# A change to a kernel

A Trainium2 kernel in raw Bass. Each change is traced through the code before it is run; then its result is given, and at the end why.

## The inputs

The reference program's inputs, by name, type and shape:

~~~text
dense_ctx: float32 [2048, 16]
ids: int32 [2048, 39]
tbl_0: float32 [125000, 16]
tbl_1: float32 [125000, 16]
tbl_2: float32 [125000, 16]
tbl_3: float32 [125000, 16]
tbl_4: float32 [1250, 16]
tbl_5: float32 [125000, 16]
tbl_6: float32 [1250, 16]
tbl_7: float32 [1000, 16]
tbl_8: float32 [1000, 16]
tbl_9: float32 [12500, 16]
tbl_10: float32 [125000, 16]
tbl_11: float32 [12500, 16]
tbl_12: float32 [1000, 16]
tbl_13: float32 [1250, 16]
tbl_14: float32 [1000, 16]
tbl_15: float32 [125000, 16]
tbl_16: float32 [1000, 16]
tbl_17: float32 [1250, 16]
tbl_18: float32 [12500, 16]
tbl_19: float32 [1250, 16]
tbl_20: float32 [1250, 16]
tbl_21: float32 [125000, 16]
tbl_22: float32 [12500, 16]
tbl_23: float32 [1000, 16]
tbl_24: float32 [125000, 16]
tbl_25: float32 [125000, 16]
tbl_26: float32 [12500, 16]
tbl_27: float32 [1250, 16]
tbl_28: float32 [1250, 16]
tbl_29: float32 [1000, 16]
tbl_30: float32 [125000, 16]
tbl_31: float32 [1000, 16]
tbl_32: float32 [1250, 16]
tbl_33: float32 [125000, 16]
tbl_34: float32 [1000, 16]
tbl_35: float32 [1000, 16]
tbl_36: float32 [1250, 16]
tbl_37: float32 [125000, 16]
tbl_38: float32 [1250, 16]
W_top1: float32 [272, 512]
b_top1: float32 [512]
W_top2: float32 [512, 256]
b_top2: float32 [256]
W_top3: float32 [256, 1]
L0_rec_W0: float32 [1521, 128]
L0_rec_W1: float32 [2496, 128]
L0_rec_W2: float32 [2496, 128]
L0_rec_b0: float32 [128]
L0_rec_b1: float32 [128]
L0_rec_b2: float32 [128]
~~~

## The kernel

This version passes the check below.

~~~python
from contextlib import ExitStack
from functools import partial
import numpy as np
import concourse.bass as bass
from concourse import mybir
F32 = mybir.dt.float32
F32R = mybir.dt.float32r
I32 = mybir.dt.int32
ALU = mybir.AluOpType
ACT = mybir.ActivationFunctionType
AX = mybir.AxisListType
P = 128
BATCH = 2048
FIELDS = 39
DIM = 16
TILES = BATCH // P
DB = 4
BPT = DIM // DB
BLOCKS = TILES * BPT
COLS = DB * P
LAYER = 128
HIDDEN = LAYER // 2
DELTAS = 3
OFFSETS = FIELDS // 2 + 1
K0 = -(-OFFSETS // DELTAS)
ROWS0 = FIELDS * DELTAS
FQ = 4
GB = 32
KF = -(-FIELDS // FQ)
NG = HIDDEN // GB
XROWS = FIELDS + K0 * DELTAS - 1
PAIR = 2
SG = KF // PAIR
KINDS = ("N" * -(-K0 // PAIR), "PNDPDPPNPN", "PNDPDPPNPN")
SLOTS = tuple(len(k) for k in KINDS)
WHOLE_W = [(layer, i) for layer in (1, 2) for i in range(SLOTS[layer]) if KINDS[layer][i] == "N"]
SPLIT_W = [(layer, i) for layer in (1, 2) for i in range(SLOTS[layer]) if KINDS[layer][i] != "N"]
N_RING = 8
RAW_RING = 2
P_RING = 4
D_RING = 4
GATHERS = (11, 10, 10, 8)
SCR = 4
XC = 2
READ0_AFTER, READ1_AFTER = (7,9,9), (7,9,9)
READ_X_AFTER = 7
DENSE = 16
H1, H2 = 512, 256
M1, M2 = H1 // P, H2 // P
CHUNKS = BATCH // COLS
assert SLOTS[1] == SLOTS[2] == NG * SG and KF % PAIR == 0 and BPT == 4 and SCR == BPT
assert sum(GATHERS) == FIELDS
def slots_before(kinds, layer, m, i=0):
    s0, s1, s2 = (sum(k in kinds for k in KINDS[n]) for n in range(3))
    within = sum(k in kinds for k in KINDS[layer][:i])
    peeled = isinstance(m, int)
    step = s0 + s1 + s2
    first = 2 * s0 + s1
    last = first + step * (BLOCKS - 2)
    if layer == 0:
        return (m * s0 if peeled and m < 2 else m * step + (first - 2 * step)) + within
    if layer == 1:
        if peeled and m in (0, BLOCKS - 1):
            return (2 * s0 if m == 0 else last) + within
        return m * step + (first - step + s0 + within)
    if peeled and m >= BLOCKS - 2:
        return last + s1 + (m - (BLOCKS - 2)) * s2 + within
    return m * step + (first + s0 + s1 + within)
for _kinds, _ring, _size in (("N", N_RING, 1), ("P", RAW_RING, 1), ("P", P_RING, 1), ("D", D_RING, PAIR)):
    assert BPT * _size * sum(k in _kinds for ks in KINDS for k in ks) % _ring == 0
def vector_order(layer):
    tiles = [(i, k) for i in range(SLOTS[layer]) if KINDS[layer][i] == "D" for k in range(PAIR)]
    order, open_tile = [], None
    for i in range(SLOTS[layer]):
        if KINDS[layer][i] == "D":
            continue
        order.append(("slot", i))
        if open_tile:
            order.append(("rest", *open_tile))
            open_tile = None
        if tiles and tiles[0][0] <= i + 1:
            open_tile = tiles.pop(0)
            order.append(("mult", *open_tile))
    if open_tile:
        order.append(("rest", *open_tile))
    assert not tiles and order[-1] == ("slot", SLOTS[layer] - 1)
    return order
def group_index(layer, m):
    peeled = isinstance(m, int)
    if layer == 0:
        return m if peeled and m < 2 else m * 3 - 3
    if layer == 1:
        if peeled and m == 0:
            return 2
        return 3 * m if peeled and m == BLOCKS - 1 else m * 3 + 1
    if peeled and m >= BLOCKS - 2:
        return 3 * (BLOCKS - 1) + 1 + (m - (BLOCKS - 2))
    return m * 3 + 5
def build(nc, ids, tables, dense_t, w0a, w0b, w_whole, w_split, b_cin, wt1, bt1, wt2, bt2, wt3, y):
    with ExitStack() as ctx:
        def sb(name, shape, dt=F32):
            return ctx.enter_context(nc.sbuf_tensor(name, shape, dt))
        def ps(name, shape):
            return ctx.enter_context(nc.psum_tensor(name, shape, F32))
        def sem(name):
            return ctx.enter_context(nc.semaphore(name))
        x_scratch = nc.dram_tensor("x_scratch", (SCR, XROWS, COLS), F32)
        z_scratch = nc.dram_tensor("z_scratch", (2, P, BATCH), F32)
        ids_tile = sb("ids_tile", [P, FIELDS], I32)
        emb = sb("emb", [P, FIELDS * DIM])
        emb_rep = sb("emb_rep", [P, DIM, ROWS0])
        ident = sb("ident", [P, P])
        x_t = sb("x_t", [ROWS0, COLS])
        x_shift = sb("x_shift", [P, K0, COLS])
        x_copy = sb("x_copy", [P, XC, KF, COLS])
        prod = sb("prod", [P, N_RING + RAW_RING, PAIR, COLS])
        p_hi = sb("p_hi", [P, P_RING, PAIR, COLS], F32R)
        p_lo = sb("p_lo", [P, P_RING, PAIR, COLS], F32R)
        d_hi = sb("d_hi", [P, D_RING, COLS], F32R)
        d_lo = sb("d_lo", [P, D_RING, COLS], F32R)
        w0_sb = sb("w0_sb", [ROWS0, K0, LAYER])
        w_sb = sb("w_sb", [P, len(WHOLE_W), PAIR, LAYER])
        w_hi = sb("w_hi", [P, len(SPLIT_W), PAIR, LAYER], F32R)
        w_lo = sb("w_lo", [P, len(SPLIT_W), PAIR, LAYER], F32R)
        w_staged = x_copy[:, 1, :, :].rearrange("p k c -> p (k c)")[:, 0:len(SPLIT_W) * PAIR * LAYER]
        b_sb = sb("b_sb", [P, 3])
        direct01 = sb("direct01", [P, 2, COLS])
        direct2 = sb("direct2", [P, COLS])
        part01 = sb("part01", [P, BPT, P])
        part2 = sb("part2", [P, BPT, P])
        z01 = sb("z01", [P, P])
        z2 = sb("z2", [P, P])
        bt1_sb = sb("bt1_sb", [P, M1])
        bt2_sb = sb("bt2_sb", [P, M2])
        wt3_sb = sb("wt3_sb", [P, M2])
        z_all = x_copy[:, 0, 0:2 * CHUNKS, :].rearrange("p (k c) n -> p k c n", k=2)
        h1 = x_copy[:, 1, 0:2 * M1, :].rearrange("p (a m) n -> p a m n", a=2)
        h2 = prod[:, 0:2, :, :]
        y_sb = prod[0:1, 2:4, :, :].rearrange("p a b n -> p (a b) n")
        shift_flat = x_shift[:, :, :].rearrange("p k n -> p (k n)")
        wt1_z = shift_flat[:, 0:2 * H1].rearrange("p (k n) -> p k n", k=2)
        wt1_d = shift_flat[0:DENSE, 2 * H1:3 * H1]
        dense_sb = shift_flat[0:DENSE, 3 * H1:3 * H1 + BATCH]
        wt2_sb = emb_rep[:, :, :].rearrange("p d f -> p (d f)")[:, 0:M1 * H2].rearrange("p (k n) -> p k n", k=M1)
        x_rep = ps("x_rep", [ROWS0, COLS])
        hid = [ps(f"hid{layer}", [P, NG, COLS]) for layer in (1, 2)]
        acc = ps("acc", [P, 2, COLS])
        stage = ps("stage", [P, COLS])
        ids_loaded = sem("ids_loaded")
        w_loaded = sem("w_loaded")
        mlp_w_loaded = sem("mlp_w_loaded")
        w0_summed = sem("w0_summed")
        w_rounded = sem("w_rounded")
        w_parted = sem("w_parted")
        ident_zeroed = sem("ident_zeroed")
        ident_ready = sem("ident_ready")
        gathers_begun = sem("gathers_begun")
        gathered = sem("gathered")
        emb_copied = sem("emb_copied")
        transposed = sem("transposed")
        x_t_ready = sem("x_t_ready")
        scratch_written = sem("scratch_written")
        shift_loaded = sem("shift_loaded")
        copy_loaded = [sem(f"copy_loaded{i}") for i in range(SG)]
        prod_ready = sem("prod_ready")
        whole_used = sem("whole_used")
        hi_ready = sem("hi_ready")
        lo_ready = sem("lo_ready")
        split_used = sem("split_used")
        tile_staged = sem("tile_staged")
        tile_hi = sem("tile_hi")
        tile_lo = sem("tile_lo")
        tile_used = sem("tile_used")
        group_read = sem("group_read")
        hidden_ready = [sem(f"hidden_ready{layer}") for layer in (1, 2)]
        reduced = sem("reduced")
        parts01 = sem("parts01")
        parts2 = sem("parts2")
        z01_ready = sem("z01_ready")
        z2_ready = sem("z2_ready")
        z_written = sem("z_written")
        z_loaded = sem("z_loaded")
        last_z_loaded = sem("last_z_loaded")
        mlp1_done = sem("mlp1_done")
        mlp2_done = sem("mlp2_done")
        mlp3_done = sem("mlp3_done")
        h1_ready = sem("h1_ready")
        h2_ready = sem("h2_ready")
        y_ready = sem("y_ready")
        y_written = sem("y_written")
        block = ctx.enter_context(nc.Block())
        def prod_at(layer, r, i):
            if KINDS[layer][i] == "N":
                return slots_before("N", layer, r, i) % N_RING
            return N_RING + slots_before("P", layer, r, i) % RAW_RING
        def wait_multiplied(eng, layer, m, slot):
            if KINDS[layer][slot] == "D":
                eng.wait_ge(tile_staged, slots_before("D", layer, m, slot + 1) * PAIR)
            else:
                eng.wait_ge(prod_ready, slots_before("NP", layer, m, slot + 1))
        def wait_contracted(eng, layer, m, slot):
            kind = KINDS[layer][slot]
            before = slots_before(kind, layer, m, slot + 1)
            if kind == "D":
                eng.wait_ge(tile_used, before * PAIR)
            else:
                eng.wait_ge(split_used if kind == "P" else whole_used, before)
        def steps(eng, body):
            for r in range(BPT):
                body(r, r)
            with eng.Fori(1, TILES - 1) as t:
                for j in range(BPT):
                    body(t * BPT + j, 2 * BPT + j)
            for r in range(BLOCKS - BPT, BLOCKS):
                body(r, r)
        @block.sync
        def _(sp):
            def load_ids(t):
                if isinstance(t, int):
                    first = t * FIELDS
                else:
                    first = sp.snap(t * FIELDS)
                if not (isinstance(t, int) and t == 0):
                    sp.wait_ge(gathered, t * (16 * FIELDS))
                sp.dma_start(ids_tile[:, :], ids[:, bass.ds(first, FIELDS)]).then_inc(ids_loaded, 16)
            load_ids(0)
            sp.dma_start(w0_sb[:, :, :], w0a).then_inc(w_loaded, 16)
            sp.dma_start(prod[0:ROWS0, 0:2, :, :].rearrange("p a b c -> p (a b c)")[:, 0:K0 * LAYER],
                         w0b).then_inc(w_loaded, 16)
            sp.dma_start(b_sb[:, :], b_cin).then_inc(w_loaded, 16)
            sp.dma_start(w_staged, w_split).then_inc(w_loaded, 16)
            sp.dma_start(w_sb[:, :, :, :].rearrange("p a b c -> p (a b c)"), w_whole).then_inc(w_loaded, 16)
            sp.dma_start(bt1_sb[:, :], bt1).then_inc(mlp_w_loaded, 16)
            sp.dma_start(bt2_sb[:, :], bt2).then_inc(mlp_w_loaded, 16)
            sp.dma_start(wt3_sb[:, :], wt3).then_inc(mlp_w_loaded, 16)
            def load_shift(m, r):
                slot = r % SCR
                sp.wait_ge(x_t_ready, m + 1)
                sp.dma_start(x_scratch.ap()[slot, 0:FIELDS, :],
                             x_t[0:ROWS0:DELTAS, :]).then_inc(scratch_written, 16)
                sp.dma_start(x_scratch.ap()[slot, FIELDS:XROWS, :],
                             x_t[0:(XROWS - FIELDS) * DELTAS:DELTAS, :]).then_inc(scratch_written, 16)
                sp.wait_ge(scratch_written, m * 32 + 32)
                if r >= 1:
                    wait_multiplied(sp, 0, m - 1, SLOTS[0] - 1)
                for k in range(K0):
                    src = bass.AP(tensor=x_scratch, offset=(slot * XROWS + k * DELTAS) * COLS,
                                  ap=[[COLS, FIELDS], [COLS, DELTAS], [1, COLS]])
                    sp.dma_start(x_shift[0:ROWS0, k, :], src).then_inc(shift_loaded, 16)
            def load_copies(m, r):
                if r == 1:
                    sp.wait_ge(w_parted, 1)
                for i in range(SG):
                    if r >= XC:
                        wait_multiplied(sp, 2, m - XC, SLOTS[2] - SG + i)
                    for q in range(FQ):
                        src = bass.AP(tensor=x_scratch, offset=((r % SCR) * XROWS + i * PAIR * FQ + q) * COLS,
                                      ap=[[0, GB], [FQ * COLS, PAIR], [1, COLS]])
                        sp.dma_start(x_copy[q * GB:(q + 1) * GB, r % XC, i * PAIR:(i + 1) * PAIR, :],
                                     src).then_inc(copy_loaded[i], 16)
            def write_z(t):
                first = t * P if isinstance(t, int) else sp.snap(t * P)
                sp.wait_ge(z01_ready, t + 1)
                sp.wait_ge(z2_ready, t + 1)
                for k, z in enumerate((z01, z2)):
                    sp.dma_start(z_scratch.ap()[k, :, bass.ds(first, P)], z[:, :]).then_inc(z_written, 16)
            load_ids(1)
            load_shift(0, 0)
            load_shift(1, 1)
            load_copies(0, 0)
            def step(n, r, t):
                if r % BPT == 2 and r < BLOCKS - 2 * BPT:
                    load_ids(t + 2)
                if r < BLOCKS - 2:
                    load_shift(n + 2, r + 2)
                if r < BLOCKS - 1:
                    load_copies(n + 1, r + 1)
                if r >= BPT and r % BPT == 2:
                    write_z(t - 1)
            for r in range(BPT):
                step(r, r, 0)
            with sp.Fori(1, TILES - 2) as t:
                for j in range(BPT):
                    step(t * BPT + j, 2 * BPT + j, t)
            for r in range(BLOCKS - 2 * BPT, BLOCKS):
                step(r, r, r // BPT)
            wait_multiplied(sp, 0, BLOCKS - 1, SLOTS[0] - 1)
            sp.wait_ge(transposed, BLOCKS)
            sp.dma_start(wt1_z, wt1[0:2 * P, :].rearrange("(k p) n -> p k n", p=P)).then_inc(mlp_w_loaded, 16)
            sp.dma_start(wt1_d, wt1[2 * P:2 * P + DENSE, :]).then_inc(mlp_w_loaded, 16)
            sp.dma_start(wt2_sb, wt2.rearrange("(k p) n -> p k n", p=P)).then_inc(mlp_w_loaded, 16)
            sp.dma_start(dense_sb, dense_t).then_inc(mlp_w_loaded, 16)
            for i in range(SLOTS[2]):
                wait_multiplied(sp, 2, BLOCKS - 2, i)
            sp.wait_ge(z_written, 32 * (TILES - 1))
            done = (CHUNKS - 1) * COLS
            for k in range(2):
                sp.dma_start(z_all[:, k, 0:CHUNKS - 1, :], z_scratch.ap()[k, :, 0:done]).then_inc(z_loaded, 16)
            write_z(TILES - 1)
            sp.wait_ge(z_written, 32 * TILES)
            for k in range(2):
                sp.dma_start(z_all[:, k, CHUNKS - 1, :], z_scratch.ap()[k, :, done:BATCH]).then_inc(last_z_loaded, 16)
            sp.wait_ge(scratch_written, 32 * BLOCKS)
        @block.gpsimd
        def _(pool):
            nc.gpsimd.memset(ident[:, :], 0.0).then_inc(ident_zeroed, 1)
            def begin_gathers(t):
                pool.wait_ge(ids_loaded, (t + 1) * 16)
                if not (isinstance(t, int) and t == 0):
                    pool.wait_ge(emb_copied, t)
                pool.sem_inc(gathers_begun, 1)
            def gather(f):
                nc.gpsimd.indirect_dma_start(
                    out=emb[:, f * DIM:(f + 1) * DIM], out_offset=None, in_=tables[f],
                    in_offset=bass.IndirectOffsetOnAxis(ap=ids_tile[:, f:f + 1], axis=0),
                ).then_inc(gathered, 16)
            def part_slot(layer, m, r, i):
                pos = prod_at(layer, r, i)
                at = slots_before("P", layer, r, i) % P_RING
                pool.wait_ge(hi_ready, slots_before("P", layer, m, i + 1))
                nc.gpsimd.tensor_tensor(p_lo[:, at, :, :], prod[:, pos, :, :],
                                        p_hi[:, at, :, :].bitcast(F32), ALU.subtract).then_inc(lo_ready, 1)
            p_slots = [[i for i in range(SLOTS[layer]) if KINDS[layer][i] == "P"] for layer in range(3)]
            def step(n, r, t):
                if r < 2:
                    todo = [f for f in range(FIELDS) if f % 2 == r]
                elif r < BLOCKS - BPT - 2:
                    f = sum(GATHERS[:(r - 2) % BPT])
                    todo = list(range(f, f + GATHERS[(r - 2) % BPT]))
                else:
                    todo = []
                work = [(1, n, r, i) for i in p_slots[1]]
                if r >= 1:
                    work += [(2, n - 1, r - 1, i) for i in p_slots[2]]
                for i, w in enumerate(work):
                    part_slot(*w)
                    if i == 1 and todo and r % BPT == 2:
                        begin_gathers(t + 2)
                    if i >= 2 and todo:
                        gather(todo.pop(0))
                for f in todo:
                    gather(f)
            begin_gathers(0)
            for f in range(FIELDS):
                gather(f)
            pool.wait_ge(ident_zeroed, 1)
            nc.gpsimd.affine_select(out=ident[:, :], in_=ident[:, :], compare_op=ALU.not_equal, fill=1.0,
                                    base=0, pattern=[[-1, P]], channel_multiplier=1).then_inc(ident_ready, 1)
            begin_gathers(1)
            for r in range(BPT):
                step(r, r, 0)
            with pool.Fori(1, TILES - 2) as t:
                for j in range(BPT):
                    step(t * BPT + j, 2 * BPT + j, t)
            for r in range(BLOCKS - 2 * BPT, BLOCKS):
                step(r, r, r // BPT)
            for i in p_slots[2]:
                part_slot(2, BLOCKS - 1, BLOCKS - 1, i)
        @block.scalar
        def _(act):
            def copy_emb(t):
                act.wait_ge(gathered, (t + 1) * (16 * FIELDS))
                if not (isinstance(t, int) and t == 0):
                    act.wait_ge(transposed, t * BPT)
                src = emb[:, :].rearrange("p (f d) -> p d f", d=DIM).unsqueeze(3).to_broadcast([P, DIM, FIELDS, DELTAS])
                dst = emb_rep[:, :, :].rearrange("p d (f j) -> p d f j", j=DELTAS)
                nc.scalar.activation(dst, src, ACT.Copy).then_inc(emb_copied, 1)
            def read_x(m, r):
                act.wait_ge(transposed, m + 1)
                if r >= 1:
                    act.wait_ge(scratch_written, m * 32)
                nc.scalar.activation(x_t[:, :], x_rep[:, :], ACT.Copy).then_inc(x_t_ready, 1)
            def read_hidden(layer, m, r, g):
                wait_contracted(act, layer, m, SLOTS[layer] - 1)
                if r >= 1:
                    for i in range(g * SG, (g + 1) * SG):
                        if i == (g + 1) * SG - 1 or KINDS[layer + 1][i + 1:(g + 1) * SG].count("D") == 0 and KINDS[layer + 1][i] == "D":
                            wait_multiplied(act, layer + 1, m - 1, i)
                for q in range(FQ):
                    last = nc.scalar.activation(
                        hid[layer][q * GB:(q + 1) * GB, g, :],
                        acc[g * GB:(g + 1) * GB, group_index(layer, r) % 2, :], ACT.Relu,
                        bias=b_sb[g * GB:(g + 1) * GB, layer:layer + 1])
                last.then_inc(hidden_ready[layer], 1)
            def read_direct(layer, m, r):
                wait_contracted(act, layer, m, SLOTS[layer] - 1)
                bank = acc[:, group_index(layer, r) % 2, :]
                if layer < 2:
                    if layer == 0 and r >= 2:
                        act.wait_ge(reduced, m - 1)
                    nc.scalar.activation(direct01[layer * HIDDEN:(layer + 1) * HIDDEN, r % 2, :],
                                         bank[HIDDEN:LAYER, :], ACT.Relu,
                                         bias=b_sb[HIDDEN:LAYER, layer:layer + 1]).then_inc(group_read, 1)
                else:
                    if r >= 1:
                        act.wait_ge(parts2, m)
                    nc.scalar.activation(direct2[:, :], bank, ACT.Relu,
                                         bias=b_sb[:, layer:layer + 1]).then_inc(group_read, 1)
            def round_slot(layer, m, r, i):
                pos = prod_at(layer, r, i)
                index = slots_before("P", layer, r, i)
                act.wait_ge(prod_ready, slots_before("NP", layer, m, i + 1))
                if index >= P_RING:
                    act.wait_ge(split_used, slots_before("P", layer, m, i) + (1 - P_RING))
                nc.scalar.activation(p_hi[:, index % P_RING, :, :], prod[:, pos, :, :], ACT.Copy).then_inc(hi_ready, 1)
            def round_tile(layer, m, r, i, k):
                index = slots_before("D", layer, r, i) * PAIR + k
                act.wait_ge(tile_staged, slots_before("D", layer, m, i) * PAIR + (k + 1))
                if index >= D_RING:
                    act.wait_ge(tile_used, slots_before("D", layer, m, i) * PAIR + (k + 1 - D_RING))
                nc.scalar.activation(d_hi[:, index % D_RING, :], stage[:, :], ACT.Copy).then_inc(tile_hi, 1)
            def round_layer(layer, m, r, between):
                for what, i, *k in vector_order(layer):
                    if what == "slot" and KINDS[layer][i] == "P":
                        round_slot(layer, m, r, i)
                    if what == "mult":
                        round_tile(layer, m, r, i, *k)
                    for after, read in between:
                        if what == "slot" and i == after:
                            read()
            act.wait_ge(w_loaded, 16 * 5)
            nc.scalar.activation(w_hi[:, :, :, :].rearrange("p a b c -> p (a b c)"), w_staged,
                                 ACT.Copy).then_inc(w_rounded, 1)
            copy_emb(0)
            read_x(0, 0)
            read_x(1, 1)
            read_hidden(0, 0, 0, 0)
            read_hidden(0, 0, 0, 1)
            read_direct(0, 0, 0)
            def step(n, r, t):
                def read_last_layer():
                    if r >= 2:
                        read_direct(2, n - 2, r - 2)
                def read_first_layer(part):
                    if r < BLOCKS - 1:
                        if part < NG:
                            read_hidden(0, n + 1, r + 1, part)
                        else:
                            read_direct(0, n + 1, r + 1)
                def read_next_x():
                    if r < BLOCKS - 2:
                        read_x(n + 2, r + 2)
                def read_middle_layer(part):
                    if part < NG:
                        read_hidden(1, n, r, part)
                    else:
                        read_direct(1, n, r)
                if r % BPT == 2 and r < BLOCKS - BPT:
                    copy_emb(t + 1)
                round_layer(1, n, r, [(1, read_last_layer), (READ_X_AFTER, read_next_x)]
                            + [(i, partial(read_first_layer, part)) for part, i in enumerate(READ0_AFTER)])
                middle = [(i, partial(read_middle_layer, part)) for part, i in enumerate(READ1_AFTER)]
                if r >= 1:
                    round_layer(2, n - 1, r - 1, middle)
                else:
                    for _, read in middle:
                        read()
            for r in range(BPT):
                step(r, r, 0)
            with act.Fori(1, TILES - 1) as t:
                for j in range(BPT):
                    step(t * BPT + j, 2 * BPT + j, t)
            for r in range(BLOCKS - BPT, BLOCKS):
                step(r, r, TILES - 1)
            round_layer(2, BLOCKS - 1, BLOCKS - 1,
                        [(1, lambda: read_direct(2, BLOCKS - 2, BLOCKS - 2))])
            read_direct(2, BLOCKS - 1, BLOCKS - 1)
            act.wait_ge(mlp_w_loaded, 16 * 7)
            def read_h1(c):
                for i in range(0, M1, 2):
                    act.wait_ge(mlp1_done, M1 * c + i + 1)
                    if c >= 2:
                        act.wait_ge(mlp2_done, M2 * (c - 1))
                    nc.scalar.activation(h1[:, c % 2, i, :], hid[i // NG][:, i % NG, :], ACT.Relu,
                                         bias=bt1_sb[:, i:i + 1]).then_inc(h1_ready, 1)
            def read_h2(c):
                act.wait_ge(mlp2_done, M2 * c + 1)
                if c >= 2:
                    act.wait_ge(mlp3_done, c - 1)
                nc.scalar.activation(h2[:, c % 2, 0, :], acc[:, 0, :], ACT.Relu,
                                     bias=bt2_sb[:, 0:1]).then_inc(h2_ready, 1)
            def write_y(c):
                act.wait_ge(mlp3_done, c + 1)
                nc.scalar.activation(y_sb[:, c, :], stage[0:1, :], ACT.Copy).then_inc(y_ready, 1)
                act.wait_ge(y_ready, c + 1)
                act.dma_start(y[:, c * COLS:(c + 1) * COLS], y_sb[:, c, :]).then_inc(y_written, 16)
            read_h1(0)
            for c in range(CHUNKS):
                if c + 1 < CHUNKS:
                    read_h1(c + 1)
                read_h2(c)
                if c >= 1:
                    write_y(c - 1)
            write_y(CHUNKS - 1)
            act.wait_ge(y_written, 16 * CHUNKS)
        @block.vector
        def _(dve):
            dve.wait_ge(w_loaded, 16 * 5)
            nc.vector.tensor_tensor(
                w0_sb[:, :, :], w0_sb[:, :, :],
                prod[0:ROWS0, 0:2, :, :].rearrange("p a b c -> p (a b c)")[:, 0:K0 * LAYER]
                .rearrange("p (k s) -> p k s", k=K0), ALU.add).then_inc(w0_summed, 1)
            dve.wait_ge(w_rounded, 1)
            nc.vector.tensor_tensor(
                w_lo[:, :, :, :].rearrange("p a b c -> p (a b c)"), w_staged,
                w_hi[:, :, :, :].rearrange("p a b c -> p (a b c)").bitcast(F32),
                ALU.subtract).then_inc(w_parted, 1)
            dve.wait_ge(w0_summed, 1)
            def free_slot(layer, m, r, i):
                kind = KINDS[layer][i]
                ring = N_RING if kind == "N" else RAW_RING
                if slots_before(kind, layer, r, i) >= ring:
                    dve.wait_ge(whole_used if kind == "N" else lo_ready,
                                slots_before(kind, layer, m, i) + (1 - ring))
                return prod_at(layer, r, i)
            def products0(m, r):
                dve.wait_ge(shift_loaded, (m + 1) * (16 * K0))
                dve.wait_ge(transposed, m + 1)
                for i in range(SLOTS[0]):
                    k, n = i * PAIR, min(PAIR, K0 - i * PAIR)
                    slot = free_slot(0, m, r, i)
                    nc.vector.tensor_tensor(
                        prod[0:ROWS0, slot, 0:n, :],
                        x_rep[:, :].unsqueeze(1).to_broadcast([ROWS0, n, COLS]),
                        x_shift[0:ROWS0, k:k + n, :], ALU.mult).then_inc(prod_ready, 1)
            def products(layer, m, r):
                for n, (what, i, *tile) in enumerate(vector_order(layer)):
                    g, pair = divmod(i, SG)
                    index = slots_before("D", layer, r, i) * PAIR + sum(tile)
                    count = slots_before("D", layer, m, i) * PAIR + sum(tile)
                    if what != "rest":
                        if g == 0 and not sum(tile):
                            dve.wait_ge(copy_loaded[pair], (m + 1) * (16 * FQ))
                        if n == 0 or i == SG:
                            dve.wait_ge(hidden_ready[layer - 1], m * NG + (g + 1))
                    left = hid[layer - 1][:, g, :]
                    if what == "slot":
                        slot = free_slot(layer, m, r, i)
                        nc.vector.tensor_tensor(
                            prod[:, slot, :, :], left.unsqueeze(1).to_broadcast([P, PAIR, COLS]),
                            x_copy[:, r % XC, pair * PAIR:(pair + 1) * PAIR, :], ALU.mult).then_inc(prod_ready, 1)
                    if what == "mult":
                        if index >= 1:
                            dve.wait_ge(tile_lo, count)
                        nc.vector.tensor_tensor(stage[:, :], left, x_copy[:, r % XC, pair * PAIR + tile[0], :],
                                                ALU.mult).then_inc(tile_staged, 1)
                    if what == "rest":
                        dve.wait_ge(tile_hi, count + 1)
                        nc.vector.tensor_tensor(d_lo[:, index % D_RING, :], stage[:, :],
                                                d_hi[:, index % D_RING, :].bitcast(F32),
                                                ALU.subtract).then_inc(tile_lo, 1)
            def sum_block(direct, part, slot):
                return nc.vector.tensor_reduce(
                    part[:, slot, :], direct.rearrange("p (d b) -> p b d", d=DB), AX.X, ALU.add)
            def sum_tile(part, z):
                return nc.vector.tensor_reduce(z[:, :], part[:, :, :].rearrange("p j b -> p b j"), AX.X, ALU.add)
            def sum01(m, r, t):
                dve.wait_ge(group_read, group_index(1, m) + 1)
                if r >= BPT and r % BPT == 0:
                    dve.wait_ge(z01_ready, t)
                sum_block(direct01[:, r % 2, :], part01, r % BPT).then_inc(reduced, 1)
                if r % BPT == BPT - 1:
                    dve.wait_ge(reduced, m + 1)
                    if r >= BPT:
                        dve.wait_ge(z_written, t * 32)
                    sum_tile(part01, z01).then_inc(z01_ready, 1)
            def sum2(m, r, t):
                dve.wait_ge(group_read, group_index(2, m) + 1)
                if r >= BPT and r % BPT == 0:
                    dve.wait_ge(z2_ready, t)
                sum_block(direct2[:, :], part2, r % BPT).then_inc(parts2, 1)
                if r % BPT == BPT - 1:
                    dve.wait_ge(parts2, m + 1)
                    if r >= BPT:
                        dve.wait_ge(z_written, t * 32)
                    sum_tile(part2, z2).then_inc(z2_ready, 1)
            products0(0, 0)
            def step(n, r, t):
                if r < BLOCKS - 1:
                    products0(n + 1, r + 1)
                if r >= 1:
                    sum01(n - 1, r - 1, t if r % BPT >= 1 else t - 1)
                products(1, n, r)
                if r >= 2:
                    sum2(n - 2, r - 2, t if r % BPT >= 2 else t - 1)
                if r >= 1:
                    products(2, n - 1, r - 1)
            for r in range(BPT):
                step(r, r, 0)
            with dve.Fori(1, TILES - 1) as t:
                for j in range(BPT):
                    step(t * BPT + j, 2 * BPT + j, t)
            for r in range(BLOCKS - BPT, BLOCKS):
                step(r, r, TILES - 1)
            products(2, BLOCKS - 1, BLOCKS - 1)
            sum2(BLOCKS - 2, BLOCKS - 2, TILES - 1)
            sum01(BLOCKS - 1, BLOCKS - 1, TILES - 1)
            sum2(BLOCKS - 1, BLOCKS - 1, TILES - 1)
            dve.wait_ge(mlp_w_loaded, 16 * 7)
            def bias_relu(out, bank, bias):
                return nc.vector.tensor_scalar(out, bank, bias, 0.0, ALU.add, ALU.max)
            def read_h1(c):
                for i in range(1, M1, 2):
                    dve.wait_ge(mlp1_done, M1 * c + i + 1)
                    if c >= 2:
                        dve.wait_ge(mlp2_done, M2 * (c - 1))
                    bias_relu(h1[:, c % 2, i, :], hid[i // NG][:, i % NG, :],
                              bt1_sb[:, i:i + 1]).then_inc(h1_ready, 1)
            read_h1(0)
            for c in range(CHUNKS):
                if c + 1 < CHUNKS:
                    read_h1(c + 1)
                dve.wait_ge(mlp2_done, M2 * (c + 1))
                if c >= 2:
                    dve.wait_ge(mlp3_done, c - 1)
                bias_relu(h2[:, c % 2, 1, :], acc[:, 1, :], bt2_sb[:, 1:2]).then_inc(h2_ready, 1)
        @block.tensor
        def _(pe):
            def transpose_block(m, r, t):
                pe.wait_ge(emb_copied, t + 1)
                if r >= 1:
                    wait_multiplied(pe, 0, m - 1, SLOTS[0] - 1)
                    pe.wait_ge(x_t_ready, m)
                for d in range(DB):
                    last = nc.tensor.transpose(x_rep[:, d * P:(d + 1) * P], emb_rep[:, (r % BPT) * DB + d, :],
                                               ident[:, :])
                last.then_inc(transposed, 1)
            def contract(layer, m, r):
                bank = acc[:, group_index(layer, r) % 2, :]
                if group_index(layer, r) >= 2:
                    pe.wait_ge(group_read, group_index(layer, m) - 1)
                def product(w, rhs, first=False, last=False):
                    return nc.tensor.matmul(bank, w, rhs, start=first, stop=last)
                order = [item for item in vector_order(layer) if item[0] != "mult"]
                for n, (_, i, *tile) in enumerate(order):
                    kind = KINDS[layer][i]
                    start, stop = n == 0, n == len(order) - 1
                    if kind == "N":
                        pe.wait_ge(prod_ready, slots_before("NP", layer, m, i + 1))
                        slot = prod_at(layer, r, i)
                        tiles = min(PAIR, K0 - i * PAIR) if layer == 0 else PAIR
                        for k in range(tiles):
                            if layer == 0:
                                w, rhs = w0_sb[:, i * PAIR + k, :], prod[0:ROWS0, slot, k, :]
                            else:
                                w, rhs = w_sb[:, WHOLE_W.index((layer, i)), k, :], prod[:, slot, k, :]
                            last = product(w, rhs, start and k == 0, stop and k == tiles - 1)
                        last.then_inc(whole_used, 1)
                    if kind == "P":
                        e = SPLIT_W.index((layer, i))
                        at = slots_before("P", layer, r, i) % P_RING
                        pe.wait_ge(hi_ready, slots_before("P", layer, m, i + 1))
                        for k in range(PAIR):
                            product(w_hi[:, e, k, :], p_hi[:, at, k, :], start and k == 0)
                            product(w_lo[:, e, k, :], p_hi[:, at, k, :])
                        pe.wait_ge(lo_ready, slots_before("P", layer, m, i + 1))
                        for k in range(PAIR):
                            last = product(w_hi[:, e, k, :], p_lo[:, at, k, :], False, stop and k == PAIR - 1)
                        last.then_inc(split_used, 1)
                    if kind == "D":
                        e, k = SPLIT_W.index((layer, i)), tile[0]
                        at = (slots_before("D", layer, r, i) * PAIR + k) % D_RING
                        pe.wait_ge(tile_lo, slots_before("D", layer, m, i) * PAIR + (k + 1))
                        product(w_hi[:, e, k, :], d_hi[:, at, :], start)
                        product(w_lo[:, e, k, :], d_hi[:, at, :])
                        product(w_hi[:, e, k, :], d_lo[:, at, :], False, stop).then_inc(tile_used, 1)
            def mlp1(c):
                pe.wait_ge(z_loaded if c < CHUNKS - 1 else last_z_loaded, 32)
                for i in range(M1):
                    bank, cols = hid[i // NG][:, i % NG, :], slice(i * P, (i + 1) * P)
                    if c >= 1:
                        pe.wait_ge(h1_ready, M1 * c)
                    nc.tensor.matmul(bank, wt1_z[:, 0, cols], z_all[:, 0, c, :], start=True, stop=False)
                    nc.tensor.matmul(bank, wt1_z[:, 1, cols], z_all[:, 1, c, :], start=False, stop=False)
                    nc.tensor.matmul(bank, wt1_d[:, cols], dense_sb[:, c * COLS:(c + 1) * COLS],
                                     start=False, stop=True).then_inc(mlp1_done, 1)
            def mlp2(c):
                pe.wait_ge(h1_ready, M1 * (c + 1))
                if c >= 1:
                    pe.wait_ge(h2_ready, M2 * c)
                for i in range(M2):
                    for k in range(M1):
                        last = nc.tensor.matmul(acc[:, i, :], wt2_sb[:, k, i * P:(i + 1) * P], h1[:, c % 2, k, :],
                                                start=(k == 0), stop=(k == M1 - 1))
                    last.then_inc(mlp2_done, 1)
            def mlp3(c):
                pe.wait_ge(h2_ready, M2 * (c + 1))
                if c >= 1:
                    pe.wait_ge(y_ready, c)
                for k in range(M2):
                    last = nc.tensor.matmul(stage[0:1, :], wt3_sb[:, k:k + 1], h2[:, c % 2, k, :],
                                            start=(k == 0), stop=(k == M2 - 1))
                last.then_inc(mlp3_done, 1)
            pe.wait_ge(ident_ready, 1)
            transpose_block(0, 0, 0)
            transpose_block(1, 1, 0)
            pe.wait_ge(w0_summed, 1)
            contract(0, 0, 0)
            pe.wait_ge(w_parted, 1)
            def step(n, r, t):
                if r < BLOCKS - 1:
                    contract(0, n + 1, r + 1)
                if r < BLOCKS - 2:
                    transpose_block(n + 2, r + 2, t if r % BPT < 2 else t + 1)
                contract(1, n, r)
                if r >= 1:
                    contract(2, n - 1, r - 1)
            for r in range(BPT):
                step(r, r, 0)
            with pe.Fori(1, TILES - 1) as t:
                for j in range(BPT):
                    step(t * BPT + j, 2 * BPT + j, t)
            for r in range(BLOCKS - BPT, BLOCKS):
                step(r, r, TILES - 1)
            contract(2, BLOCKS - 1, BLOCKS - 1)
            pe.wait_ge(mlp_w_loaded, 16 * 7)
            pe.wait_ge(group_read, 3 * BLOCKS)
            mlp1(0)
            for c in range(CHUNKS):
                if c + 1 < CHUNKS:
                    mlp1(c + 1)
                mlp2(c)
                if c >= 1:
                    mlp3(c - 1)
            mlp3(CHUNKS - 1)
def kernel(**inputs):
    import concourse.bacc as bacc
    from concourse.bass_utils import run_bass_kernel_spmd
    nc = bacc.Bacc("TRN2", target_bir_lowering=False, num_devices=1)
    arrays = {}
    def given(name, a):
        a = np.ascontiguousarray(a)
        arrays[name] = a
        return nc.dram_tensor(name, a.shape, mybir.dt.from_np(a.dtype), kind="ExternalInput").ap()
    def arr(name):
        return np.asarray(inputs[name])
    ids = given("ids_in", arr("ids").reshape(TILES, P, FIELDS).transpose(1, 0, 2).reshape(P, TILES * FIELDS))
    tables = [given(f"tbl_{f}_in", arr(f"tbl_{f}")) for f in range(FIELDS)]
    dense_t = given("dense_t_in", arr("dense_ctx").T)
    w = arr("L0_rec_W0").reshape(FIELDS, FIELDS, LAYER)
    pairs = [np.zeros((FIELDS, DELTAS, K0, LAYER), w.dtype) for _ in range(2)]
    fields = np.arange(FIELDS)
    for k in range(K0):
        for j in range(DELTAS):
            delta = k * DELTAS + j
            if delta < OFFSETS:
                pairs[0][:, j, k] = w[fields, (fields + delta) % FIELDS]
                if delta > 0:
                    pairs[1][:, j, k] = w[(fields + delta) % FIELDS, fields]
    w0a = given("w0a_in", pairs[0].reshape(ROWS0, K0, LAYER))
    w0b = given("w0b_in", pairs[1].reshape(ROWS0, K0 * LAYER))
    def by_tile(w):
        full = np.zeros((KF * FQ, HIDDEN, LAYER), w.dtype)
        full[:FIELDS] = w.reshape(FIELDS, HIDDEN, LAYER)
        return full.reshape(KF, FQ, NG, GB, LAYER).transpose(1, 3, 2, 0, 4).reshape(P, NG * SG, PAIR * LAYER)
    w12 = np.stack([by_tile(arr("L0_rec_W1")), by_tile(arr("L0_rec_W2"))], axis=1)
    w_whole, w_split = (given(name, np.stack([w12[:, layer - 1, i] for layer, i in which], axis=1).reshape(P, -1))
                        for name, which in (("w_whole_in", WHOLE_W), ("w_split_in", SPLIT_W)))
    b_cin = given("b_cin_in", np.stack([arr(f"L0_rec_b{i}") for i in range(3)], axis=1))
    wt1 = given("wt1_in", arr("W_top1"))
    bt1 = given("bt1_in", arr("b_top1").reshape(M1, P).T)
    wt2 = given("wt2_in", arr("W_top2"))
    bt2 = given("bt2_in", arr("b_top2").reshape(M2, P).T)
    wt3 = given("wt3_in", arr("W_top3").reshape(M2, P).T)
    y = nc.dram_tensor("y_out", (1, BATCH), F32, kind="ExternalOutput").ap()
    build(nc, ids, tables, dense_t, w0a, w0b, w_whole, w_split, b_cin, wt1, bt1, wt2, bt2, wt3, y)
    result = run_bass_kernel_spmd(nc, [arrays], core_ids=[0])
    return result.results[0]["y_out"].reshape(BATCH, 1)
~~~

## The check

Each version is built for the chip and then run in the instruction-level simulator with its race detector on. The run must end, and the outputs must be finite and agree with the reference within bounds. A version can fail by a data race, a semaphore race, a deadlock, NaN or inf, wrong values, a read of memory that it has not written, or a refusal by the build. The simulator fills memory that was never written with NaN and refuses most reads of bytes that still belong to an earlier tile. The race detector takes semaphore waits and drains, with what follows from them, as order. Queue order serves between TensorE's matmuls and transposes, except in the row-tile case below; on another engine it does not order a compute instruction's write after an earlier compute instruction's read, whatever the distance. It also counts as data races, when nothing orders them, two engines on one PSUM bank and 32-partition quadrant, reads included; two matmuls from different row tiles of one tiling mode into one bank and quadrant; and two Pool instructions in which different Q7 cores both read or both write the same 16 partitions, the cores being counted from each operand's start partition. A wait on an engine's compute instruction covers its earlier compute instructions. Most reads of SBUF or PSUM bytes last written under another tensor's name are refused, padding included.

## Change 1, to the kernel above

~~~diff
--- before.py
+++ after.py
@@ -31,11 +31,11 @@
 XROWS = FIELDS + K0 * DELTAS - 1
 PAIR = 2
 SG = KF // PAIR
-KINDS = ("N" * -(-K0 // PAIR), "PNDPDPPNPN", "PNDPDPPNPN")
+KINDS = ("F" * -(-K0 // PAIR), "PNDPDPPNPN", "PNDPDPPNPN")
 SLOTS = tuple(len(k) for k in KINDS)
 WHOLE_W = [(layer, i) for layer in (1, 2) for i in range(SLOTS[layer]) if KINDS[layer][i] == "N"]
 SPLIT_W = [(layer, i) for layer in (1, 2) for i in range(SLOTS[layer]) if KINDS[layer][i] != "N"]
-N_RING = 8
+N_RING = 4
 RAW_RING = 2
 P_RING = 4
 D_RING = 4
@@ -43,7 +43,11 @@
 SCR = 4
 XC = 2
 READ0_AFTER, READ1_AFTER = (7,9,9), (7,9,9)
-READ_X_AFTER = 7
+READ_X_AFTER = 3
+SUM01_AFTER = 5
+FIRST_AFTER = (5, 6, 8, 9)
+assert all(KINDS[1][i] != "D" for i in (*READ0_AFTER, READ_X_AFTER, SUM01_AFTER))
+assert all(KINDS[2][i] != "D" for i in (*READ1_AFTER, *FIRST_AFTER))
 DENSE = 16
 H1, H2 = 512, 256
 M1, M2 = H1 // P, H2 // P
@@ -51,23 +55,19 @@
 assert SLOTS[1] == SLOTS[2] == NG * SG and KF % PAIR == 0 and BPT == 4 and SCR == BPT
 assert sum(GATHERS) == FIELDS
 def slots_before(kinds, layer, m, i=0):
-    s0, s1, s2 = (sum(k in kinds for k in KINDS[n]) for n in range(3))
+    s1, s2 = (sum(k in kinds for k in KINDS[n]) for n in (1, 2))
     within = sum(k in kinds for k in KINDS[layer][:i])
     peeled = isinstance(m, int)
-    step = s0 + s1 + s2
-    first = 2 * s0 + s1
-    last = first + step * (BLOCKS - 2)
-    if layer == 0:
-        return (m * s0 if peeled and m < 2 else m * step + (first - 2 * step)) + within
+    last = s1 + (s1 + s2) * (BLOCKS - 2)
     if layer == 1:
         if peeled and m in (0, BLOCKS - 1):
-            return (2 * s0 if m == 0 else last) + within
-        return m * step + (first - step + s0 + within)
+            return (0 if m == 0 else last) + within
+        return m * (s1 + s2) + (within - s2)
     if peeled and m >= BLOCKS - 2:
         return last + s1 + (m - (BLOCKS - 2)) * s2 + within
-    return m * step + (first + s0 + s1 + within)
+    return m * (s1 + s2) + (2 * s1 + within)
 for _kinds, _ring, _size in (("N", N_RING, 1), ("P", RAW_RING, 1), ("P", P_RING, 1), ("D", D_RING, PAIR)):
-    assert BPT * _size * sum(k in _kinds for ks in KINDS for k in ks) % _ring == 0
+    assert BPT * _size * sum(k in _kinds for ks in KINDS[1:] for k in ks) % _ring == 0
 def vector_order(layer):
     tiles = [(i, k) for i in range(SLOTS[layer]) if KINDS[layer][i] == "D" for k in range(PAIR)]
     order, open_tile = [], None
@@ -113,7 +113,7 @@
         x_t = sb("x_t", [ROWS0, COLS])
         x_shift = sb("x_shift", [P, K0, COLS])
         x_copy = sb("x_copy", [P, XC, KF, COLS])
-        prod = sb("prod", [P, N_RING + RAW_RING, PAIR, COLS])
+        prod = sb("prod", [P, SLOTS[0] + N_RING + RAW_RING, PAIR, COLS])
         p_hi = sb("p_hi", [P, P_RING, PAIR, COLS], F32R)
         p_lo = sb("p_lo", [P, P_RING, PAIR, COLS], F32R)
         d_hi = sb("d_hi", [P, D_RING, COLS], F32R)
@@ -162,6 +162,8 @@
         scratch_written = sem("scratch_written")
         shift_loaded = sem("shift_loaded")
         copy_loaded = [sem(f"copy_loaded{i}") for i in range(SG)]
+        first_ready = sem("first_ready")
+        first_used = sem("first_used")
         prod_ready = sem("prod_ready")
         whole_used = sem("whole_used")
         hi_ready = sem("hi_ready")
@@ -190,16 +192,23 @@
         y_written = sem("y_written")
         block = ctx.enter_context(nc.Block())
         def prod_at(layer, r, i):
+            if layer == 0:
+                return i
             if KINDS[layer][i] == "N":
-                return slots_before("N", layer, r, i) % N_RING
-            return N_RING + slots_before("P", layer, r, i) % RAW_RING
+                return SLOTS[0] + slots_before("N", layer, r, i) % N_RING
+            return SLOTS[0] + N_RING + slots_before("P", layer, r, i) % RAW_RING
         def wait_multiplied(eng, layer, m, slot):
-            if KINDS[layer][slot] == "D":
+            if layer == 0:
+                eng.wait_ge(first_ready, m * SLOTS[0] + (slot + 1))
+            elif KINDS[layer][slot] == "D":
                 eng.wait_ge(tile_staged, slots_before("D", layer, m, slot + 1) * PAIR)
             else:
                 eng.wait_ge(prod_ready, slots_before("NP", layer, m, slot + 1))
         def wait_contracted(eng, layer, m, slot):
             kind = KINDS[layer][slot]
+            if kind == "F":
+                eng.wait_ge(first_used, m * SLOTS[0] + (slot + 1))
+                return
             before = slots_before(kind, layer, m, slot + 1)
             if kind == "D":
                 eng.wait_ge(tile_used, before * PAIR)
@@ -251,6 +260,8 @@
                 if r == 1:
                     sp.wait_ge(w_parted, 1)
                 for i in range(SG):
+                    if r == 1:
+                        wait_multiplied(sp, 1, 0, i)
                     if r >= XC:
                         wait_multiplied(sp, 2, m - XC, SLOTS[2] - SG + i)
                     for q in range(FQ):
@@ -513,17 +524,18 @@
                     dve.wait_ge(whole_used if kind == "N" else lo_ready,
                                 slots_before(kind, layer, m, i) + (1 - ring))
                 return prod_at(layer, r, i)
-            def products0(m, r):
-                dve.wait_ge(shift_loaded, (m + 1) * (16 * K0))
-                dve.wait_ge(transposed, m + 1)
-                for i in range(SLOTS[0]):
-                    k, n = i * PAIR, min(PAIR, K0 - i * PAIR)
-                    slot = free_slot(0, m, r, i)
-                    nc.vector.tensor_tensor(
-                        prod[0:ROWS0, slot, 0:n, :],
-                        x_rep[:, :].unsqueeze(1).to_broadcast([ROWS0, n, COLS]),
-                        x_shift[0:ROWS0, k:k + n, :], ALU.mult).then_inc(prod_ready, 1)
-            def products(layer, m, r):
+            def products0(m, r, i):
+                if i == 0:
+                    dve.wait_ge(shift_loaded, (m + 1) * (16 * K0))
+                    dve.wait_ge(transposed, m + 1)
+                if r >= 1:
+                    dve.wait_ge(first_used, m * SLOTS[0] + (i + 1 - SLOTS[0]))
+                k, n = i * PAIR, min(PAIR, K0 - i * PAIR)
+                nc.vector.tensor_tensor(
+                    prod[0:ROWS0, i, 0:n, :],
+                    x_rep[:, :].unsqueeze(1).to_broadcast([ROWS0, n, COLS]),
+                    x_shift[0:ROWS0, k:k + n, :], ALU.mult).then_inc(first_ready, 1)
+            def products(layer, m, r, between):
                 for n, (what, i, *tile) in enumerate(vector_order(layer)):
                     g, pair = divmod(i, SG)
                     index = slots_before("D", layer, r, i) * PAIR + sum(tile)
@@ -549,6 +561,9 @@
                         nc.vector.tensor_tensor(d_lo[:, index % D_RING, :], stage[:, :],
                                                 d_hi[:, index % D_RING, :].bitcast(F32),
                                                 ALU.subtract).then_inc(tile_lo, 1)
+                    for after, work in between:
+                        if what == "slot" and i == after:
+                            work()
             def sum_block(direct, part, slot):
                 return nc.vector.tensor_reduce(
                     part[:, slot, :], direct.rearrange("p (d b) -> p b d", d=DB), AX.X, ALU.add)
@@ -574,17 +589,24 @@
                     if r >= BPT:
                         dve.wait_ge(z_written, t * 32)
                     sum_tile(part2, z2).then_inc(z2_ready, 1)
-            products0(0, 0)
+            for m in range(2):
+                for i in range(SLOTS[0]):
+                    products0(m, m, i)
             def step(n, r, t):
-                if r < BLOCKS - 1:
-                    products0(n + 1, r + 1)
-                if r >= 1:
-                    sum01(n - 1, r - 1, t if r % BPT >= 1 else t - 1)
-                products(1, n, r)
+                sums = []
+                if r >= 1:
+                    sums = [(SUM01_AFTER, partial(sum01, n - 1, r - 1, t if r % BPT >= 1 else t - 1))]
+                products(1, n, r, sums)
                 if r >= 2:
                     sum2(n - 2, r - 2, t if r % BPT >= 2 else t - 1)
-                if r >= 1:
-                    products(2, n - 1, r - 1)
+                firsts = []
+                if r < BLOCKS - 2:
+                    firsts = [(after, partial(products0, n + 2, r + 2, i)) for i, after in enumerate(FIRST_AFTER)]
+                if r >= 1:
+                    products(2, n - 1, r - 1, firsts)
+                else:
+                    for _, first in firsts:
+                        first()
             for r in range(BPT):
                 step(r, r, 0)
             with dve.Fori(1, TILES - 1) as t:
@@ -592,7 +614,7 @@
                     step(t * BPT + j, 2 * BPT + j, t)
             for r in range(BLOCKS - BPT, BLOCKS):
                 step(r, r, TILES - 1)
-            products(2, BLOCKS - 1, BLOCKS - 1)
+            products(2, BLOCKS - 1, BLOCKS - 1, [])
             sum2(BLOCKS - 2, BLOCKS - 2, TILES - 1)
             sum01(BLOCKS - 1, BLOCKS - 1, TILES - 1)
             sum2(BLOCKS - 1, BLOCKS - 1, TILES - 1)
@@ -635,8 +657,8 @@
                 for n, (_, i, *tile) in enumerate(order):
                     kind = KINDS[layer][i]
                     start, stop = n == 0, n == len(order) - 1
-                    if kind == "N":
-                        pe.wait_ge(prod_ready, slots_before("NP", layer, m, i + 1))
+                    if kind in "FN":
+                        wait_multiplied(pe, layer, m, i)
                         slot = prod_at(layer, r, i)
                         tiles = min(PAIR, K0 - i * PAIR) if layer == 0 else PAIR
                         for k in range(tiles):
@@ -645,7 +667,7 @@
                             else:
                                 w, rhs = w_sb[:, WHOLE_W.index((layer, i)), k, :], prod[:, slot, k, :]
                             last = product(w, rhs, start and k == 0, stop and k == tiles - 1)
-                        last.then_inc(whole_used, 1)
+                        last.then_inc(whole_used if kind == "N" else first_used, 1)
                     if kind == "P":
                         e = SPLIT_W.index((layer, i))
                         at = slots_before("P", layer, r, i) % P_RING
@@ -698,10 +720,10 @@
             contract(0, 0, 0)
             pe.wait_ge(w_parted, 1)
             def step(n, r, t):
+                if r < BLOCKS - 2:
+                    transpose_block(n + 2, r + 2, t if r % BPT < 2 else t + 1)
                 if r < BLOCKS - 1:
                     contract(0, n + 1, r + 1)
-                if r < BLOCKS - 2:
-                    transpose_block(n + 2, r + 2, t if r % BPT < 2 else t + 1)
                 contract(1, n, r)
                 if r >= 1:
                     contract(2, n - 1, r - 1)
~~~

### Trace

1. Hunks in diff order.
- Layer 0 kind becomes "F", N_RING goes from 8 to 4, READ_X_AFTER from 7 to 3, and SUM01_AFTER, FIRST_AFTER and asserts are new.
- `slots_before` counts layers 1 and 2 only.
- `prod` has SLOTS[0]+N_RING+RAW_RING slots; new semaphores `first_ready` and `first_used`.
- `prod_at`, `wait_multiplied` and `wait_contracted` get a layer 0 case.
- `load_copies` at r == 1 waits on products of layer 1, block 0.
- DVE: `products0` works per slot, two blocks ahead, interleaved into `products(2, ...)`; `sum01` moves after slot 5 of `products(1, ...)`.
- PE: "F" handling, and `transpose_block(n + 2)` before `contract(0, n + 1)`.

2. Sizes and build asserts. K0 = 7, so SLOTS[0] = 4, and 4+4+2 = 10 slots, as before (8+2), so SBUF does not grow. "PNDPDPPNPN" has P at 0,3,5,6,8, N at 1,7,9 and D at 2,4. Indices 3,5,6,7,8,9 are not D. Ring asserts: N 4·6 = 24 mod 4 = 0; P 4·10 = 40 mod 2 and 4 = 0; D 4·2·4 = 32 mod 4 = 0. `vector_order(0)` gives four slots and ends in slot 3. Closed.

3. Does `slots_before` match the order (1,0),(1,1),(2,0),(1,2),(2,1)...? For (1,m) the truth is m·s1+(m-1)·s2, and the code gives m(s1+s2)-s2. Block 63: s1+62(s1+s2) = 63s1+62s2, right. For (2,m) the truth is (m+2)s1+m·s2; the code agrees. Blocks 62 and 63 give 64s1+62s2, and s2 more. In the loop r = 8+j is congruent to 4t+j modulo 4, so slots agree. Closed.

4. N ring of 4. `free_slot` waits whole_used >= c-3, which is the use of number c-4. At (1,n) slot 1 that is (1,n-1) slot 9; at slot 9 it is (2,n-2) slot 7; at (2,n-1) slot 9 it is (1,n) slot 7. PE contracts in the same order, and `contract(1,n)` through slot 7 needs earlier products, rounding and lows, and ACT's `read_direct(2,n-2)`. No reuse is early and none waits on itself.

5. F slots. `products0(m,r,i)` waits first_used >= 4m+i-3, which is `contract(0,m-1)` slot i. For m = 1 this is 1..4, given by `contract(0, 0, 0)`, issued before `step(0)`. The first writer of slots 0 and 1 is the w0b DMA; DVE reads it and then has `dve.wait_ge(w0_summed, 1)`. At the end h2 and y_sb lie on slots 0..3; ACT and DVE write h2 after mlp2_done, behind every contract on PE. The Trainium skill's TensorE page states that matmuls complete in program order. Only rows 0:117 are written and read. Closed.

6. Start-up. PE: transpose 0; transpose 1 needs first_ready 4 and x_t_ready 1; then contract(0,0); transpose 2 needs first_ready 8. DVE's products0(1) needs shift_loaded 224 and transposed 2. SP issues `load_shift(1, 1)` before `load_copies(0, 0)`, waiting x_t_ready 2 from `read_x(1, 1)`, which needs transposed 2. Everything advances; contract(0,0) precedes the transpose that needs 8.

7. x_rep bank. ACT reads it in `read_x(m)`, DVE in products0(m). DVE waits shift_loaded (m+1)·112, whose DMAs follow x_t_ready m+1, so the two reads are ordered. PE rewrites after `wait_multiplied(pe, 0, m - 1, 3)` (first_ready 4m) and x_t_ready m. No bank conflict.

8. Middle step n as a cycle search. PE transpose(n+2) needs products0(n+1) (DVE step n-1) and read_x(n+1) (ACT step n-1). ACT read_x(n+2) after slot 3 needs that transpose and scratch_written 32(n+2), from SP step n-1. SP load_shift(n+2) then runs, and comes before load_copies(n+1), which waits on products(2,n-1). DVE's products0(n+2) after slot 5 of products(2,n-1) needs exactly load_shift(n+2) and contract(0,n+1). That contract waits group_read >= 3n-1, met by read_direct(1,n-1) at ACT's step n-1. No cycle.

9. At r%4 == 2 PE blocks on emb_copied t+2 before contract(0,n+1). `copy_emb(t + 1)` leads ACT's step and waits transposed 4t+4, which is block n+1, from PE step n-1; its last gathers come from Pool step n-1. SP's `load_ids(t + 2)` waits on those same gathers. Pool step n-1 uses only step n-1 roundings. Closed.

10. `sum01(n-1)` after slot 5: waits group_read 3n-1, reached at ACT's previous step. ACT's read_direct(0,n+1), after slot 9, waits reduced >= n, given by this sum; DVE's slots 5 and below need nothing from that read. At a tile end the z_written count t·32 belongs to SP step 4t+2, earlier. direct01 half n+1 was last read by sum01(n-1), so the overwrite is ordered.

11. Earlier read_x loosens load_shift. Scratch slot (n+2)%4 held block n-2. ACT's x_t_ready n+3 follows its wait on (1,n) slot 0, and DVE had waited on every copy_loaded of block n-2 and its shift_loaded before that. x_t itself is guarded by scratch_written 32(n+2). Closed.

12. Can copies of two blocks share copy_loaded[i] in flight? Formerly x_t_ready 3 implied more of products(1,0). Now slot 3 does not cover pair 4, whose first read is mult (4,0) after slot 5. The new `wait_multiplied(sp, 1, 0, i)` supplies it: i = 4 waits tile_staged 4, behind the DVE wait copy_loaded[4] >= 64. For r >= 2 the wait on (2,m-2) slot 5+i follows all of products(1,m-1) on DVE. SP issued load_shift(2) first, so this wait holds up nothing needed by products(1,0). No semaphore race.

13. x_copy overwrites. Pair i of group 1 is slot 5+i; the group 0 reads of pairs 0..3 precede slot 5, and mult (4,0),(4,1) precede slot 9. Buffer 1's first load keeps `w_parted`. shift_loaded: loads of m+1 follow first_ready 4(m+1), hence the wait for m.

14. hid banks. read_hidden(0,n+1) at ACT slot 7 waits first_used 4(n+2), then tile_staged through slot 4 for g = 0 and prod_ready of slot 9 for g = 1. These are the last DVE reads of each bank. PE acc groups keep their order 3n, 3n+1, 3n+2, as the swap moves only the transpose.

15. Tail. products0(63) runs at r = 61; SP's reuse of x_shift waits first_ready 256 and transposed 64. z_all needs products(2,62). The final products call passes `[]`. Closed.

16. No fault found. The riskiest change is the earlier read_x, which lets copies of block 1 follow sooner; `wait_multiplied(sp, 1, 0, i)` closes it. The x_rep chain and the ring of 4 also hold. The forecast is a pass.

Verdict before the run: it passes the check (chance of passing: 91 in 100).

### Result

The version passed the check.

## Why change 1 passed

A near version deadlocked:

~~~text
DeadlockException: Deadlock detected!
simulate(): machine quiescent with 8 timeline(s) still parked — deadlock:
  The program has branches, so an instruction said to be still to come may never run.
  Core 0: SP is stuck at I-107 (DMACopy, kernel.py:246): x_t_ready (Sem112) is 2 and must be >= 3. Everything found on this core that adds to it has run; ACT I-1730 (Activation, kernel.py:379) is the last in program order.
  Core 0: PL is stuck at I-1009 (TensorTensor, kernel.py:328): hi_ready (Sem124) is 5 and must be >= 6. ACT I-1790 (Activation, kernel.py:412) would add 1, but comes 1 instruction after I-1789, where ACT is stuck; 114 more instructions would add to it.
[cut]
~~~

From that version to this one:

~~~diff
--- before.py
+++ after.py
@@ -44,7 +44,9 @@
 XC = 2
 READ0_AFTER, READ1_AFTER = (7,9,9), (7,9,9)
-READ_X_AFTER = 4
+READ_X_AFTER = 3
 SUM01_AFTER = 5
-FIRST_AFTER = (4, 6, 8, 9)
+FIRST_AFTER = (5, 6, 8, 9)
+assert all(KINDS[1][i] != "D" for i in (*READ0_AFTER, READ_X_AFTER, SUM01_AFTER))
+assert all(KINDS[2][i] != "D" for i in (*READ1_AFTER, *FIRST_AFTER))
 DENSE = 16
 H1, H2 = 512, 256
@@ -259,4 +261,6 @@
                     sp.wait_ge(w_parted, 1)
                 for i in range(SG):
+                    if r == 1:
+                        wait_multiplied(sp, 1, 0, i)
                     if r >= XC:
                         wait_multiplied(sp, 2, m - XC, SLOTS[2] - SG + i)
~~~

`round_layer` and `products` run an interleaved callback only when `what == "slot" and i == after`, and `vector_order` emits no "slot" item for a D slot. With kinds "PNDPDPPNPN", index 4 is D.

In the near version `READ_X_AFTER = 4` therefore never matched, and `read_next_x` was never issued. Only `read_x(0, 0)` and `read_x(1, 1)` raised `x_t_ready`. `load_shift(2, 2)` needs 3. The message shows this: `x_t_ready` "is 2 and must be >= 3", and everything found that adds to it has run. The other parked engines likely follow from it.

`FIRST_AFTER = (4, ...)` had the same fault: from r = 1 on, slot 0 of `products0` would never be issued. This is hidden behind the first stall, so not run separately.

The passing version uses 3 and (5, 6, 8, 9), with SUM01_AFTER at 5: all non-D, and the two new asserts enforce it. The rule comes from the code. The near version also lacked the extra `wait_multiplied(sp, 1, 0, i)`; its message does not test that line.

On a chip. No chip run of this version is shown, and a pass in the simulator leaves that open.

The trace in hindsight. The forecast was right. Step 2 decided it: "Indices 3,5,6,7,8,9 are not D", though it never says that a D index silently drops the callback. Step 16 ranks the earlier `read_x` as riskiest, but for the copies it lets in sooner, not for the index it is hooked to.

Step 5 is false in "Only rows 0:117 are written and read": on slots 0 and 1 `h2 = prod[:, 0:2, :, :]` covers 128 partitions. Step 5 is also false in "The first writer of slots 0 and 1 is the w0b DMA": that DMA fills K0 * LAYER = 896 elements per partition, and a slot holds 1024, so it touches slot 0 alone. Step 8 leaves out that `products0` also waits `transposed`, n+3 there; the shift loads imply it, so the step's conclusion stands. Step 14 places both halves of `read_hidden(0, n+1)` at slot 7, but `READ0_AFTER` is (7,9,9), so the g = 1 half runs after slot 9; its waits are as stated.

The pass settles, for the check, the cycle search of step 8 and the copy semaphores of step 12. No step rested on left-out lines.

To carry over. When work is hooked to a slot index in a filtered order, check that every hook index is one the order really emits; a hook that never matches drops its instructions and their semaphore increments.
